# A change to a kernel

A Trainium2 kernel in raw Bass. Each change is traced through the code before it is run; then its result is given, and at the end why.

## The inputs

From the reference program:

~~~python
kernel_name = 'mk_audio_tower_d1_tok_aud1d768_r4_49bbab'
~~~

The reference program's inputs, by name, type and shape:

~~~text
x: float32 [8, 80000]
L0_tok_mel_filters: float32 [40, 51]
L0_tok_dct: float32 [13, 40]
L0_tok_w_proj: float32 [13, 192]
L0_tok_b_proj: float32 [192]
L0_attn_W_qkv: float32 [192, 576]
L0_attn_b_qkv: float32 [576]
L0_attn_W_gate: float32 [192, 192]
L0_attn_b_gate: float32 [192]
L0_attn_W_proj: float32 [192, 192]
L0_attn_b_proj: float32 [192]
L0_attn_ln_g: float32 [192]
L0_attn_ln_b: float32 [192]
L0_ffn_w_router: float32 [8, 192]
L0_ffn_expert_bias: float32 [8]
L0_ffn_Wg: float32 [8, 384, 192]
L0_ffn_Wu: float32 [8, 384, 192]
L0_ffn_Wd: float32 [8, 192, 384]
L0_ffn_sg: float32 [384, 192]
L0_ffn_su: float32 [384, 192]
L0_ffn_sd: float32 [192, 384]
~~~

## The kernel

This version passes the check below. Parts that the changes do not touch are left out, as marked.

~~~python
from contextlib import ExitStack
import numpy as np
import concourse.bass as bass
from concourse import mybir
F32 = mybir.dt.float32
F32R = mybir.dt.float32r
I32 = mybir.dt.int32
ACT = mybir.ActivationFunctionType
ALU = mybir.AluOpType
AX = mybir.AxisListType
P = 128
N_SEQ = 8
FRAME = 100
STEP = 160
N_TOK = 500
N_BLK = 4
BLK = N_TOK // N_BLK
D = 192
REST = D - P
# ... lines 20 to 25 left out
N_EXP = 8
F = 384
# ... lines 28 to 34 left out
TOP = 2
N_ROW = N_SEQ * N_BLK
N_ALL = N_SEQ * N_TOK
N_TILE = (TOP * N_ALL + N_EXP * (P - 1)) // P
N_META = 2
NOWHERE = 1 << 29
def at_least(engine, semaphore, value):
    if not isinstance(value, int) or value > 0:
        engine.wait_ge(semaphore, value)
def stand(engine, passed):
    engine.sem_inc(passed, 1)
def build(nc, frames, dft, mel2, dct, w_mfcc, b_tok, w_pack, b_qk_col, b_v, b_gate_col, ln_b_col, ln_g_col,
          b_proj, head_main, head_rest, exp_bias, w_up, w_down, out):
    with ExitStack() as ctx:
        def sb(name, shape, dt=F32):
            return ctx.enter_context(nc.sbuf_tensor(name, shape, dt))
        def sem(name):
            return ctx.enter_context(nc.semaphore(name))
        bank = [ctx.enter_context(nc.psum_tensor(f"bank{i}", [P, 512], F32)) for i in range(8)]
        h_all = sb("h_all", [BLK, N_SEQ, N_BLK, D])
        logits = sb("logits", [BLK, N_ROW, N_EXP])
        ident = sb("ident", [P, P])
        stage_up = sb("stage_up", [P, 2, 2 * F])
        stage_down = sb("stage_down", [P, N_CHUNK, D])
        stage_in = [sem("stage_in0"), sem("stage_in1")]
        x_dram = nc.dram_tensor("x_dram", (N_ALL, D), F32).ap()
        slots_dram = nc.dram_tensor("slots_dram", (N_TILE * P, D + N_META), F32).ap()
        y_dram = nc.dram_tensor("y_dram", (N_ALL * TOP, D), F32).ap()
        passed = sem("passed")
        loaded = sem("loaded")
        made = sem("made")
        def load_expert(sp, e, piece):
            if piece == 0:
                sp.dma_start(stage_up[:, 0, :], w_up[e, 0:P, :]).then_inc(stage_in[0], 16)
            else:
                sp.dma_start(stage_up[0:REST, 1, :], w_up[e, P:D, :]).then_inc(stage_in[1], 16)
                sp.dma_start(stage_up[REST:P, 1, :], w_up[e, P:D, :]).then_inc(stage_in[1], 16)
                sp.dma_start(stage_down[:], w_down[e]).then_inc(stage_in[1], 16)
        attn_stage(nc, passed, sem, bank, h_all, x_dram, slots_dram, logits, ident, made, loaded, load_expert,
                   frames, dft, mel2, dct, w_mfcc, b_tok, w_pack, b_qk_col, b_v, b_gate_col, ln_b_col, ln_g_col,
                   b_proj, head_main, head_rest)
        moe_stage(nc, passed, sem, bank, h_all, x_dram, slots_dram, y_dram, logits, ident, stage_up, stage_down,
                  stage_in, load_expert, exp_bias)
        final_stage(nc, sem, h_all, y_dram, out)
def attn_stage(nc, passed, sem, bank, h_all, x_dram, slots_dram, logits, ident, made, loaded, load_expert,
               frames, dft, mel2, dct, w_mfcc, b_tok, w_pack, b_qk_col, b_v, b_gate_col, ln_b_col, ln_g_col, b_proj, head_main,
               head_rest):
    with ExitStack() as ctx:
        def sb(name, shape, dt=F32):
            return ctx.enter_context(nc.sbuf_tensor(name, shape, dt))
# ... lines 85 to 130 left out
        with ExitStack() as tok_ctx:
# ... lines 132 to 144 left out
            bias_mm, bias_out, split_hi, split_lo = sem("bias_mm"), sem("bias_out"), sem("split_hi"), sem("split_lo")
            scaled, wide_b = sem("scaled"), sem("wide_b")
            N_SMALL = 16
            with nc.Block() as block:
                @block.sync
                def _(sp):
# ... lines 151 to 157 left out
                    sp.dma_start(pack_raw[0:REST, 1, :], w_pack[P:D, :]).then_inc(pack_in, 16)
                    sp.dma_start(pack_raw[REST:P, 1, :], w_pack[P:D, :]).then_inc(pack_in, 16)
# ... lines 160 to 166 left out
                    sp.dma_start(ln_g[0:REST, 1:2], ln_g_col[P:D, :]).then_inc(wts_in, 16)
                    sp.dma_start(ln_g[REST:P, 1:2], ln_g_col[P:D, :]).then_inc(wts_in, 16)
# ... lines 169 to 175 left out
                def _(pool):
                    nc.gpsimd.memset(ident[:], 0.0).then_inc(made, 1)
# ... lines 178 to 190 left out
                    nc.gpsimd.memset(qf[REST:P, 1, :], 0.0).then_inc(made, 1)
                    nc.gpsimd.memset(kh[REST:P, HEADS_MAIN:HEADS, :], 0.0).then_inc(made, 1)
# ... lines 193 to 195 left out
                    nc.gpsimd.memset(empty_slot[:, D:D + 1].bitcast(I32), NOWHERE).then_inc(made, 1)
# ... lines 197 to 252 left out
                def _(act):
# ... lines 254 to 274 left out
                    nc.scalar.mul(bgate_half[0:REST, 1:2], bgate[0:REST, 1:2], 0.5).then_inc(split_hi, 1)
                @block.vector
                def _(dve):
# ... lines 278 to 288 left out
                    with dve.Fori(0, N_SEQ) as n:
                        for pair in range(2):
                            dve.wait_ge(token_mm, 2 * n + pair + 1)
# ... lines 292 to 294 left out
                    for part in range(2):
                        dve.wait_ge(split_hi, part + 1)
                        nc.vector.tensor_tensor(pack_lo[:, part, :], pack_raw[:, part, :],
                                                pack_hi[:, part, :].bitcast(F32), ALU.subtract).then_inc(split_lo, 1)
# ... lines 299 to 302 left out
        t_hn, t_z, t_a, t_x = sem("t_hn"), sem("t_z"), sem("t_a"), sem("t_x")
# ... lines 304 to 322 left out
        with nc.Block() as block:
            @block.sync
            def _(sp):
                sp.sem_inc(x_stored, 16)
                sp.dma_start(slots_dram.rearrange("(t p) c -> p t c", p=P),
                             empty_slot[:].unsqueeze(1).broadcast_to((P, N_TILE, D + N_META))).then_inc(emptied, 16)
# ... lines 329 to 337 left out
            def _(pe):
# ... lines 339 to 371 left out
                def front_gate(n):
                    pe.wait_ge(lo_hn, 2 * n + 2)
                    project(bank[0], P, COL_G, hn_t).then_inc(mm_gk, 1)
                    project(bank[1], REST, COL_G + P, hn_t).then_inc(mm_gk, 1)
                def front_k(n):
                    pe.wait_ge(lo_z, 2 * n + 2)
                    project(bank[2], P, COL_K, z_t).then_inc(mm_gk, 1)
                    project(bank[3], REST, COL_K + P, z_t).then_inc(mm_gk, 1)
                def front_q(n):
# ... lines 381 to 383 left out
                    project(bank[1], REST, COL_Q + P, z_t).then_inc(mm_q, 1)
                    for pair in range(2):
                        pe.wait_ge(kg_done, 2 * n + pair + 1)
# ... lines 387 to 476 left out
                def turn(n, nxt):
# ... lines 478 to 505 left out
            def _(act):
                def hi_parts(src_main, src_rest, dst, ready, n, signal):
# ... lines 508 to 510 left out
                    nc.scalar.copy(dst[0:REST, 2, :], src_rest[0:REST, 0:N_TOK]).then_inc(signal, 1)
# ... lines 512 to 532 left out
                def head_rows(n, grp):
                    act.wait_ge(kf_done, 2 * n + (1 if grp == 1 else 2))
                    for h in range(grp * GRP, (grp + 1) * GRP):
# ... lines 536 to 538 left out
                        ins = nc.scalar.activation(kh[0:m, h, :], kf[0:m, half, :], ACT.Copy, scale=mask[:, j:j + 1])
# ... lines 540 to 544 left out
                def turn(n, nxt):
# ... lines 546 to 553 left out
                    if n is not None:
                        hi_parts(bank[4], bank[5], x_t, t_x, n, hi_x)
# ... lines 556 to 560 left out
                turn(None, 0)
                with act.Fori(0, N_SEQ - 1) as n:
                    turn(n, n + 1)
                turn(N_SEQ - 1, None)
            @block.vector
            def _(dve):
                LN_STEPS = 3
                LN_PER_SEQ = 3
                def norm_stats(src, which):
# ... lines 570 to 573 left out
                    stand(dve, passed)
# ... lines 575 to 578 left out
                    stand(dve, passed)
# ... lines 580 to 588 left out
                def lo_parts(src_main, src_rest, dst, hi_ready, n, signal):
# ... lines 590 to 593 left out
                    nc.vector.tensor_tensor(dst[REST:P, 2, :], src_rest[0:REST, 0:N_TOK], dst[0:REST, 2, :].bitcast(F32),
# ... lines 595 to 597 left out
                def norm_h_apply(n, which):
                    at_least(dve, t_hn, 2 * n)
                    norm_apply(lambda t: h_all[:, n, t, :], hn, which, hn_done)
                def norm_hn_stats(n, which):
                    dve.wait_ge(hn_done, n + 1)
                    stand(dve, passed)
                    norm_stats(lambda t: hn[:, t, :], which + 1)
                def norm_hn_apply(n, which):
                    at_least(dve, t_z, 2 * n)
                    norm_apply(lambda t: hn[:, t, :], z, which + 1, z_done)
                pieces = [norm_h_stats, norm_h_apply, norm_hn_stats, norm_hn_apply]
                def normalize(n, t):
# ... lines 610 to 615 left out
                    nc.vector.tensor_tensor(attn[:, t, :].rearrange("p (h e) -> p h e", e=DH), o[:, :, 0:DH],
                                            rden[:].unsqueeze(2).broadcast_to((BLK, HEADS, DH)),
                                            ALU.mult).then_inc(attn_done, 1)
                def attention(n, nxt, which):
                    for g in range(N_SC):
                        if g % 2 == 0:
                            dve.wait_ge(scores_done, n * N_SC + g + 1)
                            nc.vector.tensor_tensor(probs[:, g % 3, :].rearrange("p (j l) -> p j l", j=GRP),
                                                    bank[4][0:BLK, 0:GRP * BLK].rearrange("p (j l) -> p j l", j=GRP),
                                                    causal[:].unsqueeze(1).broadcast_to((BLK, GRP, BLK)),
# ... lines 626 to 631 left out
                def attention_out(n):
                    lo_parts(bank[4], bank[5], a_t, hi_a, n, lo_a)
                    dve.wait_ge(hb_done, n + 1)
                    for pair in range(2):
                        dve.wait_ge(mm_proj, 2 * n + pair + 1)
                        ts = slice(2 * pair, 2 * pair + 2)
                        nc.vector.tensor_tensor(h_all[:, n, ts, :],
                                                bank[6 + pair][0:BLK, 0:2 * D].rearrange("p (t d) -> p t d", t=2),
# ... lines 640 to 664 left out
                def front_q(n):
# ... lines 666 to 672 left out
                    for pair in range(2):
                        dve.wait_ge(mm_v, 2 * n + pair + 1)
                        for t in (2 * pair, 2 * pair + 1):
                            ins = nc.vector.tensor_tensor(
                                v_aug[:, t, :, 0:DH],
                                bank[2 + pair][0:BLK, (t % 2) * D:(t % 2 + 1) * D].rearrange("p (h e) -> p h e", e=DH),
                                bv_bc[:].rearrange("p (h e) -> p h e", e=DH), ALU.add)
                        ins.then_inc(v_done, 1)
                def front_state(n):
                    for half, (dst, heads, mask, m) in enumerate([
                            (state, HEADS_MAIN, hm_main, P), (state_r, HEADS - HEADS_MAIN, hm_rest, REST)]):
                        dve.wait_ge(mm_kv, 2 * n + half + 1)
                        for t in range(N_BLK - 1):
                            ins = nc.vector.tensor_tensor(
# ... lines 687 to 689 left out
                                mask[:].unsqueeze(2).broadcast_to((m, heads, VA)), ALU.mult)
                        ins.then_inc(masked, 1)
                    for t in range(1, N_BLK - 1):
# ... lines 693 to 696 left out
                        ins2 = nc.vector.tensor_tensor(state_r[0:REST, t + 1, :], state_r[0:REST, t + 1, :],
                                                       state_r[0:REST, t, :], ALU.add)
# ... lines 699 to 702 left out
                def turn(n, nxt):
                    if n is None:
                        for piece in pieces:
                            piece(nxt, 0)
# ... lines 707 to 710 left out
                    if n is not None:
                        attention_out(n)
                        dve.wait_ge(h_done, 2 * n + 2)
                        stand(dve, passed)
# ... lines 715 to 724 left out
                    if n is not None:
                        dve.wait_ge(mm_rt, n + 1)
                        nc.vector.tensor_copy(logits[:, bass.ds(n * N_BLK, N_BLK), :],
# ... lines 728 to 732 left out
                turn(None, 0)
                with dve.Fori(0, N_SEQ - 1) as n:
                    turn(n, n + 1)
                turn(N_SEQ - 1, None)
            @block.gpsimd
            def _(pool):
# ... lines 739 to 741 left out
                def attention(n, nxt):
                    for g in range(1, N_SC, 2):
# ... lines 744 to 747 left out
                        nc.gpsimd.tensor_tensor(p3, p3, causal[:].unsqueeze(1).broadcast_to((BLK, GRP, BLK)),
                                                ALU.mult).then_inc(probs_pool, 1)
                def residual(n):
                    at_least(pool, h_done, 2 * n)
                    nc.gpsimd.tensor_tensor(hb[:], h_all[:, n, :, :],
                                            bproj_bc[:].unsqueeze(1).broadcast_to((BLK, N_BLK, D)),
                                            ALU.add).then_inc(hb_done, 1)
                def turn(n, nxt):
# ... lines 756 to 764 left out
                turn(None, 0)
                with pool.Fori(0, N_SEQ - 1) as n:
                    turn(n, n + 1)
                turn(N_SEQ - 1, None)
def moe_stage(nc, passed, sem, bank, h_all, x_dram, slots_dram, y_dram, logits, ident, stage_up, stage_down,
              stage_in, load_expert, exp_bias):
    SHARED = N_EXP
# ... lines 772 to 777 stand in the diff
        up_hi = sb("up_hi", [P, N_EXP + 1, 2, 2 * F], F32R)
# ... lines 779 to 795 stand in the diff
        ones = sb("ones", [BLK, BLK])
        tile_start = sb("tile_start", [BLK, N_ROW])
        tile_no = sb("tile_no", [1, N_TILE])
        row = sb("row", [BLK, N_ROW])
        row2 = sb("row2", [BLK, N_ROW])
# ... lines 801 to 807 stand in the diff
        RANK = 4
        above = silu[0:BLK, 0:RANK * N_EXP * N_EXP].rearrange("p (r e j) -> p r e j", r=RANK, e=N_EXP)
        equal = prod[0:BLK, 0:RANK * N_EXP * N_EXP].rearrange("p (r e j) -> p r e j", r=RANK, e=N_EXP)
        n_tiles = sb("n_tiles", [BLK, N_EXP])
        first_tile = sb("first_tile", [BLK, N_EXP])
        last_tile = sb("last_tile", [BLK, N_EXP])
        tile_expert_f = sb("tile_expert_f", [1, N_TILE])
        tile_expert = sb("tile_expert", [1, N_TILE], I32)
        slot = sb("slot", [BLK, TOP, N_ROW])
        meta = sb("meta", [BLK, N_ROW, TOP, N_META])
        bias_in, consts = sem("bias_in"), sem("consts")
        split_hi = [sem("split_hi_0"), sem("split_hi_1")]
# ... lines 820 to 836 stand in the diff
            return weights[:, bass.ds(e, 1), :, :].rearrange("p o f c -> p (o f) c")
        def split_lo_by(engine, ops, e, n, piece):
            engine.wait_ge(split_hi[piece], n + 1)
            stand(engine, passed)
            up = ops.tensor_tensor(up_part(up_lo, e, piece), stage_up[:, piece, :],
                                   up_part(up_hi, e, piece).bitcast(F32), ALU.subtract)
            if piece == 0:
                up.then_inc(split_lo[0], 1)
            else:
                ops.tensor_tensor(down_part(down_lo, e), stage_down[:], down_part(down_hi, e).bitcast(F32),
                                  ALU.subtract).then_inc(split_lo[1], 1)
# ... lines 848 to 931 stand in the diff
                nc.gpsimd.memset(earlier[:], 1.0).then_inc(consts, 1)
                nc.gpsimd.memset(before[:], 1.0).then_inc(consts, 1)
                nc.gpsimd.memset(ones[:], 1.0).then_inc(consts, 1)
                nc.gpsimd.iota(tile_start[:], pattern=[[P, N_ROW]], base=0, channel_multiplier=0,
                               allow_small_or_imprecise_dtypes=True).then_inc(consts, 1)
                nc.gpsimd.iota(tile_no[:], pattern=[[1, N_TILE]], base=0, channel_multiplier=0,
                               allow_small_or_imprecise_dtypes=True).then_inc(consts, 1)
                nc.gpsimd.iota(meta[:, :, :, 0].bitcast(I32), pattern=[[TOP * BLK, N_ROW], [1, TOP]], base=0,
                               channel_multiplier=TOP).then_inc(consts, 1)
                pool.wait_ge(consts, 7)
                nc.gpsimd.affine_select(out=earlier[:], in_=earlier[:], compare_op=ALU.is_ge, fill=0.0, base=-1,
# ... lines 943 to 1000 stand in the diff
                    for which, (b, signal) in enumerate([(G, mm_g), (U, mm_u)]):
                        c = slice(which * F, (which + 1) * F)
                        o = bank[b[par]][:, 0:F]
                        nc.tensor.matmul(o, x_t[:, par, 0, :], up_hi[:, e, 0, c], start=True, stop=False)
                        nc.tensor.matmul(o, x_t[:, par, 0, :], up_lo[:, e, 0, c], start=False, stop=False)
                        nc.tensor.matmul(o, x_t[:, par, 1, :], up_hi[:, e, 0, c], start=False, stop=False)
                        nc.tensor.matmul(o, x_t[:, par, 2, :], up_hi[:, e, 1, c], start=False, stop=False)
                        nc.tensor.matmul(o, x_t[:, par, 2, :], up_lo[:, e, 1, c], start=False, stop=True
                                         ).then_inc(signal, 1)
                def transpose_h(i):
                    at_least(pe, lo_h, i)
                    pe.wait_ge(prod_done, i + 1)
                    for f in range(N_CHUNK):
                        mm = nc.tensor.transpose(bank[H][:, f * P:(f + 1) * P], prod[:, f * P:(f + 1) * P], ident[:])
                    mm.then_inc(t_h, 1)
                def down(i, par, e, shared):
                    pe.wait_ge(lo_h, i + 1)
                    if shared:
                        at_least(pe, added, i - 1)
                    else:
                        pe.wait_ge(y_ready, i - CARRY + 1)
                    o = bank[Y[par]][:, 0:D]
# ... lines 1023 to 1026 left out
                                              stop=(f == N_CHUNK - 1))
                    mm.then_inc(mm_y, 1)
                def expert_of(i, kind):
                    if kind != "routed":
                        return SHARED
                    return pe.value_load(tile_expert[0:1, bass.ds(i - CARRY, 1)], min_val=0, max_val=N_EXP - 1)
                def start_pair(i, kind):
# ... lines 1034 to 1046 stand in the diff
                pe.wait_ge(consts, 9)
                pe.wait_ge(counts_in, 1)
                flat = lambda a: a.rearrange("p r e -> p (r e)")
                nc.tensor.matmul(bank[X][0:BLK, 0:N_ROW * N_EXP], before[:], flat(chosen[:]), start=True, stop=False,
                                 skip_group_check=True)
                nc.tensor.matmul(bank[X][0:BLK, 0:N_ROW * N_EXP], ones[:], flat(prefix[:, 1]), start=False, stop=True,
                                 skip_group_check=True)
                nc.tensor.matmul(bank[H][0:BLK, 0:N_EXP], ones[:], prefix[:, 1, N_ROW - 1, :], start=True, stop=False)
                nc.tensor.matmul(bank[H][0:BLK, 0:N_EXP], ones[:], chosen[:, N_ROW - 1, :], start=False, stop=True
                                 ).then_inc(counted, 1)
                pe.wait_ge(split_lo[0], 1)
                pe.wait_ge(split_lo[1], 1)
                pe.wait_ge(routed, 1)
                transpose_x(0, 0, 0, "shared")
                def before_routed():
                    for piece in range(2):
                        pe.wait_ge(split_lo[piece], N_EXP + 1)
                def after_change():
                    pe.wait_ge(added, CARRY)
                over_tiles(pe, step, start_pair=start_pair, before_routed=before_routed, after_change=after_change)
                transpose_h(ALL_TILES - 1)
                down(ALL_TILES - 1, 1, expert_of(ALL_TILES - 1, "routed"), False)
            @block.scalar
            def _(act):
                def split_hi_of(e, n, piece):
                    act.wait_ge(stage_in[piece], (16, 48)[piece] * n + (16, 48)[piece])
                    stand(act, passed)
                    if piece == 0:
                        nc.scalar.copy(up_part(up_hi, e, 0), stage_up[:, 0, :]).then_inc(split_hi[0], 1)
                    else:
                        nc.scalar.copy(up_part(up_hi, e, 1), stage_up[:, 1, :])
                        nc.scalar.copy(down_part(down_hi, e), stage_down[:]).then_inc(split_hi[1], 1)
                def hi_of_x(i, par):
                    at_least(act, mm_u, i - 1)
# ... lines 1081 to 1087 stand in the diff
                        nc.scalar.copy(hid_hi[:], bank[H][:, 0:F].rearrange("p (f t) -> p f t", f=N_CHUNK)
                                       ).then_inc(hi_h, 1)
                    if following:
                        hi_of_x(i + 1, par ^ 1)
                    act.wait_ge(mm_g, i + 1)
# ... lines 1093 to 1104 stand in the diff
                nc.scalar.activation(scores[:], scores[:], ACT.Exp).then_inc(soft_exp, 1)
                for n, e in enumerate([SHARED, 0]):
# ... lines 1107 to 1117 stand in the diff
                def then(ins):
                    done[0] += 1
                    ins.then_inc(order, 1)
                    dve.wait_ge(order, done[0])
                wide = lambda r: r.unsqueeze(2).broadcast_to((BLK, N_ROW, N_EXP))
                per_row = lambda a: a.unsqueeze(1).broadcast_to((BLK, N_ROW, N_EXP))
                then(nc.vector.tensor_reduce(row[:], logits[:], axis=AX.X, op=ALU.max))
                nc.vector.tensor_tensor(scores[:], logits[:], wide(row[:]), ALU.subtract).then_inc(soft_in, 1)
                dve.wait_ge(soft_exp, 1)
                then(nc.vector.tensor_reduce(row[:], scores[:], axis=AX.X, op=ALU.add))
# ... lines 1128 to 1131 left out
                dve.wait_ge(consts, 9)
                for c in range(N_ROW // RANK):
                    rows = slice(c * RANK, (c + 1) * RANK)
                    for r in range(RANK):
                        mine = picks[:, c * RANK + r, :].unsqueeze(2).broadcast_to((BLK, N_EXP, N_EXP))
                        other = picks[:, c * RANK + r, :].unsqueeze(1).broadcast_to((BLK, N_EXP, N_EXP))
# ... lines 1138 to 1141 left out
                    then(nc.vector.tensor_tensor(pair3(equal), pair3(equal), earlier[:].rearrange(
                        "p e j -> p (e j)").unsqueeze(1).broadcast_to((BLK, RANK, N_EXP * N_EXP)), ALU.mult))
                    then(nc.vector.tensor_tensor(pair3(above), pair3(above), pair3(equal), ALU.add))
                    then(nc.vector.tensor_reduce(chosen[:, rows, :], above, axis=AX.X, op=ALU.add))
                then(nc.vector.tensor_scalar(chosen[:], chosen[:], TOP - 0.5, None, ALU.is_lt))
                nc.vector.memset(prefix[:, :, 0, :], 0.0)
                then(nc.vector.tensor_copy(prefix[:, 0, 1:N_ROW, :], chosen[:, 0:N_ROW - 1, :]))
                now, dist = 0, 1
                while dist < N_ROW:
                    nc.vector.tensor_copy(prefix[:, 1 - now, 0:dist, :], prefix[:, now, 0:dist, :])
                    then(nc.vector.tensor_tensor(prefix[:, 1 - now, dist:N_ROW, :], prefix[:, now, dist:N_ROW, :],
                                                 prefix[:, now, 0:N_ROW - dist, :], ALU.add))
                    now, dist = 1 - now, 2 * dist
                assert now == 1
                nc.vector.tensor_copy(row[:, 0:1], row[:, 0:1]).then_inc(counts_in, 1)
                then(nc.vector.tensor_tensor(picks[:], chosen[:], scores[:], ALU.mult))
                then(nc.vector.tensor_reduce(row[:], picks[:], axis=AX.X, op=ALU.add))
# ... lines 1159 to 1163 left out
                then(nc.vector.tensor_tensor(filled, last_tile[:].unsqueeze(2).broadcast_to((BLK, N_EXP, N_ROW)),
                                             tile_start[:].unsqueeze(1).broadcast_to((BLK, N_EXP, N_ROW)), ALU.is_gt))
                then(nc.vector.tensor_reduce(n_tiles[:], filled, axis=AX.X, op=ALU.add))
                then(nc.vector.tensor_tensor(above[:, 0], earlier[:],
                                             n_tiles[:].unsqueeze(1).broadcast_to((BLK, N_EXP, N_EXP)), ALU.mult))
                then(nc.vector.tensor_reduce(first_tile[:], above[:, 0], axis=AX.X, op=ALU.add))
                then(nc.vector.tensor_tensor(last_tile[:], first_tile[:], n_tiles[:], ALU.add))
                then(nc.vector.tensor_tensor(over, tile_no[:].unsqueeze(2).broadcast_to((1, N_TILE, N_EXP)),
                                             last_tile[0:1, :].unsqueeze(1).broadcast_to((1, N_TILE, N_EXP)), ALU.is_ge))
                then(nc.vector.tensor_reduce(tile_expert_f[:], over, axis=AX.X, op=ALU.add))
                then(nc.vector.tensor_scalar(tile_expert[:], tile_expert_f[:], float(N_EXP - 1), None, ALU.min))
                then(nc.vector.tensor_scalar(first_tile[:], first_tile[:], float(P), None, ALU.mult))
                then(nc.vector.tensor_tensor(scores[:], bank[X][0:BLK, 0:N_ROW * N_EXP].rearrange(
                    "p (r e) -> p r e", e=N_EXP), per_row(first_tile[:]), ALU.add))
                then(nc.vector.tensor_tensor(chosen[:], scores[:], chosen[:], ALU.mult))
                then(nc.vector.tensor_reduce(slot[:, 1, :], chosen[:], axis=AX.X, op=ALU.max))
                then(nc.vector.tensor_reduce(row[:], chosen[:], axis=AX.X, op=ALU.add))
                then(nc.vector.tensor_tensor(slot[:, 0, :], row[:], slot[:, 1, :], ALU.subtract))
                then(nc.vector.tensor_tensor(scores[:], scores[:], wide(slot[:, 1, :]), ALU.is_equal))
                then(nc.vector.tensor_tensor(scores[:], scores[:], picks[:], ALU.mult))
                then(nc.vector.tensor_tensor(picks[:], picks[:], scores[:], ALU.subtract))
                nc.vector.tensor_reduce(meta[:, :, 0, 1], picks[:], axis=AX.X, op=ALU.add)
                nc.vector.tensor_reduce(meta[:, :, 1, 1], scores[:], axis=AX.X, op=ALU.add).then_inc(routed, 1)
                def lo_of_x(i, par):
                    dve.wait_ge(hi_x, i + 1)
                    nc.vector.tensor_tensor(x_t[:, par, 1, :], bank[X][:, 0:P], x_t[:, par, 0, :].bitcast(F32),
                                            ALU.subtract)
                    nc.vector.tensor_tensor(x_t[REST:P, par, 2, :], bank[X][0:REST, P:2 * P],
                                            x_t[0:REST, par, 2, :].bitcast(F32), ALU.subtract).then_inc(lo_x, 1)
                def lo_of_h(i):
                    dve.wait_ge(hi_h, i + 1)
# ... lines 1195 to 1201 stand in the diff
                        lo_of_x(i + 1, par ^ 1)
                    dve.wait_ge(silu_done, i + 1)
                    dve.wait_ge(mm_u, i + 1)
                    at_least(dve, t_h, i)
                    nc.vector.tensor_tensor(prod[:], silu[:], bank[U[par]][:, 0:F], ALU.mult).then_inc(prod_done, 1)
                    if prev == "shared":
                        dve.wait_ge(mm_y, i)
                        h = h_rows[:, i - 1, :]
                        nc.vector.tensor_tensor(h, bank[Y[par ^ 1]][0:BLK, 0:D], h, ALU.add).then_inc(added, 1)
                lo_of_x(0, 0)
                over_tiles(dve, step, split_piece=lambda e, piece: split_lo_by(dve, nc.vector, e, e + 1, piece))
                lo_of_h(ALL_TILES - 1)
def final_stage(nc, sem, h_all, y_dram, out):
    with ExitStack() as ctx:
        y = ctx.enter_context(nc.sbuf_tensor("y_picks", [BLK, N_SEQ, N_BLK, TOP, D], F32))
        y_in = [sem(f"y_in{s}") for s in range(N_SEQ)]
        half_sum, summed, stored = sem("half_sum"), sem("summed"), sem("stored")
        with nc.Block() as block:
            @block.sync
            def _(sp):
                for s in range(N_SEQ):
                    rows = y_dram[s * N_TOK * TOP:(s + 1) * N_TOK * TOP, :]
                    sp.dma_start(y[:, s], rows.rearrange("(t p w) d -> p t w d", p=BLK, w=TOP)).then_inc(y_in[s], 16)
# ... lines 1225 to 1238 left out
def lay_out(x, L0_tok_mel_filters, L0_tok_dct, L0_tok_w_proj, L0_tok_b_proj, L0_attn_W_qkv, L0_attn_b_qkv,
# ... lines 1240 to 1245 left out
    dft = np.concatenate([window * np.cos(angle), -window * np.sin(angle)], axis=1).astype(np.float32)
    head_of = np.arange(P)[:, None] // DH
    return {
        "frames": x.reshape(N_SEQ, N_TOK, STEP)[:, :, :FRAME].transpose(2, 0, 1),
        "dft": dft,
        "mel2": np.concatenate([L0_tok_mel_filters.T, L0_tok_mel_filters.T], axis=0),
# ... lines 1252 to 1254 left out
        "w_pack": np.concatenate([L0_attn_W_qkv, L0_attn_W_gate, L0_attn_W_proj, L0_ffn_w_router.T], axis=1),
# ... lines 1256 to 1262 left out
        "head_rest": (head_of[:REST] == np.arange(HEADS - HEADS_MAIN)[None, :]).astype(np.float32),
        "exp_bias": L0_ffn_expert_bias,
        "w_up": np.concatenate([
            np.concatenate([L0_ffn_Wg, L0_ffn_sg[None]], axis=0).transpose(0, 2, 1),
            np.concatenate([L0_ffn_Wu, L0_ffn_su[None]], axis=0).transpose(0, 2, 1)], axis=2),
        "w_down": np.concatenate([L0_ffn_Wd, L0_ffn_sd[None]], axis=0).transpose(0, 2, 1).reshape(
            N_EXP + 1, N_CHUNK, P, D).transpose(0, 2, 1, 3),
    }
def kernel(**inputs):
# ... lines 1272 to 1276 left out
    for name in _IN_ORDER:
        a = np.ascontiguousarray(laid[name])
        arrays[f"in_{name}"] = a
        args.append(nc.dram_tensor(f"in_{name}", a.shape, mybir.dt.from_np(a.dtype), kind="ExternalInput").ap())
    out = nc.dram_tensor("out_dram", (N_SEQ, N_TOK, D), F32, kind="ExternalOutput").ap()
# ... lines 1282 to 1284 left out
~~~

## The check

Each version is built for the chip and then run in the instruction-level simulator with its race detector on. The run must end, and the outputs must be finite and agree with the reference within bounds. A version can fail by a data race, a semaphore race, a deadlock, NaN or inf, wrong values, a read of memory that it has not written, or a refusal by the build. The simulator fills memory that was never written with NaN and refuses most reads of bytes that still belong to an earlier tile.

## Change 1, to the kernel above

~~~diff
--- before.py
+++ after.py
@@ -772,6 +772,7 @@
     CARRY = N_ROW
     ALL_TILES = N_ROW + N_TILE
     X, H, Y, G, U = 0, 1, (2, 3), (4, 5), (6, 7)
+    RING = 4
     with ExitStack() as ctx:
         def sb(name, shape, dt=F32):
             return ctx.enter_context(nc.sbuf_tensor(name, shape, dt))
@@ -779,17 +780,17 @@
         up_lo = sb("up_lo", [P, N_EXP + 1, 2, 2 * F], F32R)
         down_hi = sb("down_hi", [P, N_EXP + 1, N_CHUNK, D], F32R)
         down_lo = sb("down_lo", [P, N_EXP + 1, N_CHUNK, D], F32R)
-        x_in = sb("x_in", [P, 2, D])
+        x_in = sb("x_in", [P, RING, D])
         x_t = sb("xm_t", [P, 2, 3, P], F32R)
         silu = sb("silu", [P, F])
         prod = sb("prod", [P, F])
         hid_hi = sb("hid_hi", [P, N_CHUNK, P], F32R)
         hid_lo = sb("hid_lo", [P, N_CHUNK, P], F32R)
-        y_out = sb("y_out", [P, 2, D])
+        y_out = stage_up[:].rearrange("p a c -> p (a c)")[:, 0:RING * D].rearrange("p (m d) -> p m d", d=D)
         slot_meta = sb("slot_meta", [P, N_TILE, N_META])
-        y_row = sb("y_row", [P, 2], I32)
-        send = sb("send", [BLK, 2, TOP, D + N_META])
-        send_to = sb("send_to", [BLK, 2, TOP], I32)
+        y_row = sb("y_row", [P, RING], I32)
+        send = sb("send", [BLK, RING, TOP, D + N_META])
+        send_to = sb("send_to", [BLK, RING, TOP], I32)
         bias_bc = sb("bias_bc", [BLK, N_EXP])
         earlier = sb("earlier", [BLK, N_EXP, N_EXP])
         before = sb("before", [BLK, BLK])
@@ -801,7 +802,7 @@
         scores = sb("scores", [BLK, N_ROW, N_EXP])
         picks = sb("picks", [BLK, N_ROW, N_EXP])
         chosen = sb("chosen", [BLK, N_ROW, N_EXP])
-        work = sb("work", [BLK, N_TILE * N_EXP])
+        work = x_in[0:BLK, :, :].rearrange("p m d -> p (m d)")[:, 0:N_TILE * N_EXP]
         prefix = work[:, 0:2 * N_ROW * N_EXP].rearrange("p (a r e) -> p a r e", a=2, e=N_EXP)
         filled = work[:, 0:N_EXP * N_ROW].rearrange("p (e r) -> p e r", e=N_EXP)
         over = work[0:1, :].rearrange("p (t e) -> p t e", e=N_EXP)
@@ -820,17 +821,17 @@
         split_lo = [sem("split_lo_0"), sem("split_lo_1")]
         soft_in, soft_exp, counts_in, counted, order, routed = (sem("soft_in"), sem("soft_exp"), sem("counts_in"),
                                                                 sem("counted"), sem("order"), sem("routed"))
-        x_loaded = [sem("x_loaded0"), sem("x_loaded1")]
+        x_loaded = [sem(f"x_loaded{m}") for m in range(RING)]
         t_x, hi_x, lo_x, mm_g, mm_u = sem("m_t_x"), sem("m_hi_x"), sem("m_lo_x"), sem("mm_g"), sem("mm_u")
         silu_done, prod_done, t_h, hi_h, lo_h, mm_y = (sem("silu_done"), sem("prod_done"), sem("t_h"), sem("hi_h"),
                                                        sem("lo_h"), sem("mm_y"))
         added = sem("added")
         y_ready = sem("y_ready")
-        y_sent = [sem("y_sent0"), sem("y_sent1")]
-        send_in = [sem("send_in0"), sem("send_in1")]
+        y_sent = [sem(f"y_sent{m}") for m in range(RING)]
+        send_in = [sem(f"send_in{m}") for m in range(RING)]
         rows_set = sem("rows_set")
         marked = sem("marked")
-        x_sent = [sem("x_sent0"), sem("x_sent1")]
+        x_sent = [sem(f"x_sent{m}") for m in range(RING)]
         def up_part(weights, e, part):
             return weights[:, bass.ds(e, 1), part, :].rearrange("p o c -> p (o c)")
         def down_part(weights, e):
@@ -848,84 +849,81 @@
         def over_tiles(engine, step, split_piece=None, start_pair=lambda i, kind: None, before_routed=None,
                        after_change=None):
             S, R = "shared", "routed"
+            assert RING == 4 and RING * N_EXP == CARRY and ALL_TILES % RING == 2
             step(0, 0, 0, S, None, S)
             step(1, 0, 1, S, S, S)
-            step(2, 1, 0, S, S, S)
-            assert 4 * N_EXP == CARRY
+            step(2, 0, 2, S, S, S)
             with engine.Fori(1, N_EXP) as e:
                 for piece in range(2):
                     if split_piece:
                         split_piece(e, piece)
-                    start_pair(4 * e - 1 + 2 * piece, S)
-                    step(4 * e - 1 + 2 * piece, 2 * e - 1 + piece, 1, S, S, S)
-                    step(4 * e + 2 * piece, 2 * e + piece, 0, S, S, S)
-            step(CARRY - 1, CARRY // 2 - 1, 1, S, S, R)
+                    step(4 * e - 1 + 2 * piece, e - 1 + piece, (3, 1)[piece], S, S, S)
+                    step(4 * e + 2 * piece, e, (0, 2)[piece], S, S, S)
+            step(CARRY - 1, CARRY // 4 - 1, 3, S, S, R)
             if before_routed:
                 before_routed()
-            step(CARRY, CARRY // 2, 0, R, S, R)
+            step(CARRY, CARRY // 4, 0, R, S, R)
             if after_change:
                 after_change()
-            step(CARRY + 1, CARRY // 2, 1, R, R, R)
-            step(CARRY + 2, CARRY // 2 + 1, 0, R, R, R)
-            with engine.Fori(CARRY // 2 + 1, ALL_TILES // 2 - 1) as q:
-                start_pair(2 * q + 1, R)
-                step(2 * q + 1, q, 1, R, R, R)
-                step(2 * q + 2, q + 1, 0, R, R, R)
-            step(ALL_TILES - 1, ALL_TILES // 2 - 1, 1, R, R, None)
+            for i in range(CARRY + 1, CARRY + 5):
+                step(i, i // 4, i % 4, R, R, R)
+            with engine.Fori(CARRY // 4 + 1, ALL_TILES // 4) as q:
+                for m in (1, 3):
+                    start_pair(4 * q + m, R)
+                    step(4 * q + m, q, m, R, R, R)
+                    step(4 * q + m + 1, q + m // 3, (m + 1) % 4, R, R, R)
+            step(ALL_TILES - 1, ALL_TILES // 4, 1, R, R, None)
         with nc.Block() as block:
             @block.sync
             def _(sp):
                 sp.dma_start(bias_bc[:], exp_bias.partition_broadcast(BLK)).then_inc(bias_in, 16)
-                def load_x(i, par, shared, k):
-                    at_least(sp, t_x, i - 1)
+                def load_x(i, m, shared, k):
+                    at_least(sp, t_x, i - RING + 1)
                     stand(sp, passed)
                     if shared:
-                        sp.dma_start(x_in[0:BLK, par, :], x_dram[bass.ds(i * BLK, BLK), :]).then_inc(x_loaded[par], 16)
+                        sp.dma_start(x_in[0:BLK, m, :], x_dram[bass.ds(i * BLK, BLK), :]).then_inc(x_loaded[m], 16)
                     else:
-                        sp.dma_start(x_in[:, par, :], slots_dram[bass.ds(k * P, P), 0:D]).then_inc(x_loaded[par], 16)
-                def load_send(j, half, par):
-                    at_least(sp, x_sent[par], 32 * half)
+                        sp.dma_start(x_in[:, m, :], slots_dram[bass.ds(k * P, P), 0:D]).then_inc(x_loaded[m], 16)
+                def load_send(j, turn, m):
+                    at_least(sp, x_sent[m], 32 * turn)
                     stand(sp, passed)
                     for pick in range(TOP):
-                        sp.dma_start(send[:, par, pick, 0:D], x_dram[bass.ds(j * BLK, BLK), :]).then_inc(
-                            send_in[par], 16)
-                def load_slots(k, par):
-                    load_x(CARRY + k, par, False, k)
+                        sp.dma_start(send[:, m, pick, 0:D], x_dram[bass.ds(j * BLK, BLK), :]).then_inc(send_in[m], 16)
+                def load_slots(k, m):
+                    load_x(CARRY + k, m, False, k)
                     sp.dma_start(slot_meta[:, bass.ds(k, 1), :],
-                                 slots_dram[bass.ds(k * P, P), D:D + N_META].unsqueeze(1)).then_inc(x_loaded[par], 16)
-                sp.wait_ge(consts, 1)
-                load_x(0, 0, True, 0)
-                load_x(1, 1, True, 1)
-                load_send(0, 0, 0)
-                load_send(1, 0, 1)
-                for e in (0, 1):
-                    for piece in range(2):
-                        sp.wait_ge(split_lo[piece], e + 1)
-                        load_expert(sp, e, piece)
-                load_x(2, 0, True, 0)
-                load_x(3, 1, True, 0)
+                                 slots_dram[bass.ds(k * P, P), D:D + N_META].unsqueeze(1)).then_inc(x_loaded[m], 16)
+                def next_expert(e, n, piece):
+                    sp.wait_ge(split_lo[piece], n)
+                    stand(sp, passed)
+                    load_expert(sp, e, piece)
+                for j in range(RING):
+                    load_send(j, 0, j)
+                for piece in range(2):
+                    next_expert(0, 1, piece)
+                sp.wait_ge(routed, 1)
+                for i in range(RING):
+                    load_x(i, i, True, 0)
+                for piece in range(2):
+                    next_expert(1, 2, piece)
                 with sp.Fori(1, N_EXP) as e:
                     for piece in range(2):
-                        load_x(4 * e + 2 * piece, 0, True, 0)
-                        load_x(4 * e + 2 * piece + 1, 1, True, 0)
-                        load_send(4 * e - 2 + 2 * piece, 2 * e - 1 + piece, 0)
-                        load_send(4 * e - 1 + 2 * piece, 2 * e - 1 + piece, 1)
-                        sp.wait_ge(split_lo[piece], e + 2)
-                        stand(sp, passed)
-                        load_expert(sp, e + 1, piece)
-                load_send(N_ROW - 2, N_ROW // 2 - 1, 0)
-                load_send(N_ROW - 1, N_ROW // 2 - 1, 1)
-                for par in range(2):
-                    sp.wait_ge(x_sent[par], 32 * (N_ROW // 2))
-                load_slots(0, 0)
-                load_slots(1, 1)
-                with sp.Fori(1, N_TILE // 2) as q:
-                    load_slots(2 * q, 0)
-                    load_slots(2 * q + 1, 1)
-                for par in range(2):
-                    sp.wait_ge(y_sent[par], 16 * (N_TILE // 2))
-                sp.wait_ge(stage_in[0], 16 * (N_EXP + 2))
-                sp.wait_ge(stage_in[1], 48 * (N_EXP + 2))
+                        for m in (2 * piece, 2 * piece + 1):
+                            load_x(4 * e + m, m, True, 0)
+                        for m in (2 * piece, 2 * piece + 1):
+                            load_send(4 * e + m, e, m)
+                        next_expert(e + 1, e + 2, piece)
+                for m in range(RING):
+                    sp.wait_ge(x_sent[m], 32 * (N_ROW // RING))
+                for k in range(RING):
+                    load_slots(k, k)
+                with sp.Fori(1, N_TILE // RING) as q:
+                    for m in range(RING):
+                        load_slots(RING * q + m, m)
+                for k in range(N_TILE // RING * RING, N_TILE):
+                    load_slots(k, k % RING)
+                for m in range(RING):
+                    sp.wait_ge(y_sent[m], 16 * len(range(m, N_TILE, RING)))
             @block.gpsimd
             def _(pool):
                 nc.gpsimd.memset(x_in[:], 0.0).then_inc(consts, 1)
@@ -943,58 +941,60 @@
                                         pattern=[[1, N_EXP], [-1, N_EXP]], channel_multiplier=0).then_inc(consts, 1)
                 nc.gpsimd.affine_select(out=before[:], in_=before[:], compare_op=ALU.is_ge, fill=0.0, base=-1,
                                         pattern=[[1, BLK]], channel_multiplier=-1).then_inc(consts, 1)
-                def send_block(j, half, par):
-                    at_least(pool, x_sent[par], 32 * half)
+                def send_block(j, turn, m):
+                    at_least(pool, x_sent[m], 32 * turn)
                     stand(pool, passed)
-                    nc.gpsimd.tensor_copy(send_to[:, par, :], slot[:, :, j]).then_inc(marked, 1)
-                    pool.wait_ge(send_in[par], 32 * half + 32)
+                    nc.gpsimd.tensor_copy(send_to[:, m, :], slot[:, :, j]).then_inc(marked, 1)
+                    pool.wait_ge(send_in[m], 32 * turn + 32)
                     stand(pool, passed)
-                    nc.gpsimd.tensor_copy(send[:, par, :, D:D + N_META].bitcast(I32),
+                    nc.gpsimd.tensor_copy(send[:, m, :, D:D + N_META].bitcast(I32),
                                           meta[:, j, :, :].bitcast(I32)).then_inc(marked, 1)
                     pool.wait_ge(marked, 2 * j + 2)
                     stand(pool, passed)
                     for pick in range(TOP):
                         nc.gpsimd.indirect_dma_start(
-                            out=slots_dram, out_offset=bass.IndirectOffsetOnAxis(ap=send_to[:, par, pick:pick + 1], axis=0),
-                            in_=send[:, par, pick, :], in_offset=None, bounds_check=N_TILE * P - 1,
-                            oob_is_err=False).then_inc(x_sent[par], 16)
+                            out=slots_dram, out_offset=bass.IndirectOffsetOnAxis(ap=send_to[:, m, pick:pick + 1], axis=0),
+                            in_=send[:, m, pick, :], in_offset=None, bounds_check=N_TILE * P - 1,
+                            oob_is_err=False).then_inc(x_sent[m], 16)
                 for n, e in enumerate([SHARED, 0]):
                     for piece in range(2):
                         split_lo_by(pool, nc.gpsimd, e, n, piece)
                 pool.wait_ge(routed, 1)
-                send_block(0, 0, 0)
-                send_block(1, 0, 1)
-                with pool.Fori(1, N_ROW // 2) as q:
-                    send_block(2 * q, q, 0)
-                    send_block(2 * q + 1, q, 1)
-                def send_y(k, half, par):
+                for j in range(RING):
+                    send_block(j, 0, j)
+                with pool.Fori(1, N_ROW // RING) as q:
+                    for m in range(RING):
+                        send_block(RING * q + m, q, m)
+                def send_y(k, turn, m):
                     pool.wait_ge(t_x, CARRY + k + 1)
-                    at_least(pool, y_sent[par], 16 * half)
+                    at_least(pool, y_sent[m], 16 * turn)
                     stand(pool, passed)
-                    nc.gpsimd.tensor_copy(y_row[:, par:par + 1], slot_meta[:, bass.ds(k, 1), 0].bitcast(I32)
+                    nc.gpsimd.tensor_copy(y_row[:, m:m + 1], slot_meta[:, bass.ds(k, 1), 0].bitcast(I32)
                                           ).then_inc(rows_set, 1)
                     pool.wait_ge(rows_set, k + 1)
                     pool.wait_ge(y_ready, k + 3)
                     stand(pool, passed)
                     nc.gpsimd.indirect_dma_start(
-                        out=y_dram, out_offset=bass.IndirectOffsetOnAxis(ap=y_row[:, par:par + 1], axis=0),
-                        in_=y_out[:, par, :], in_offset=None, bounds_check=N_ALL * TOP - 1,
-                        oob_is_err=False).then_inc(y_sent[par], 16)
-                send_y(0, 0, 0)
-                send_y(1, 0, 1)
-                with pool.Fori(1, N_TILE // 2) as q:
-                    send_y(2 * q, q, 0)
-                    send_y(2 * q + 1, q, 1)
+                        out=y_dram, out_offset=bass.IndirectOffsetOnAxis(ap=y_row[:, m:m + 1], axis=0),
+                        in_=y_out[:, m, :], in_offset=None, bounds_check=N_ALL * TOP - 1,
+                        oob_is_err=False).then_inc(y_sent[m], 16)
+                for k in range(RING):
+                    send_y(k, 0, k)
+                with pool.Fori(1, N_TILE // RING) as q:
+                    for m in range(RING):
+                        send_y(RING * q + m, q, m)
+                for k in range(N_TILE // RING * RING, N_TILE):
+                    send_y(k, k // RING, k % RING)
             @block.tensor
             def _(pe):
-                def transpose_x(i, half, par, kind):
+                def transpose_x(i, turn, m, kind):
                     if kind == "shared":
-                        pe.wait_ge(x_loaded[par], 16 * half + 16)
+                        pe.wait_ge(x_loaded[m], 16 * turn + 16)
                     else:
-                        pe.wait_ge(x_loaded[par], 32 * (half - CARRY // 2) + 32 + 16 * (CARRY // 2))
+                        pe.wait_ge(x_loaded[m], 32 * turn + 32 - 16 * (CARRY // RING))
                     at_least(pe, lo_x, i)
-                    nc.tensor.transpose(bank[X][:, 0:P], x_in[:, par, 0:P], ident[:])
-                    nc.tensor.transpose(bank[X][0:REST, P:2 * P], x_in[:, par, P:D], ident[:]).then_inc(t_x, 1)
+                    nc.tensor.transpose(bank[X][:, 0:P], x_in[:, m, 0:P], ident[:])
+                    nc.tensor.transpose(bank[X][0:REST, P:2 * P], x_in[:, m, P:D], ident[:]).then_inc(t_x, 1)
                 def gate_up(i, par, e):
                     pe.wait_ge(lo_x, i + 1)
                     at_least(pe, prod_done, i - 1)
@@ -1034,13 +1034,14 @@
                     if kind == "routed":
                         experts.extend(expert_of(i + k, kind) for k in (-1, 0, 1))
                 experts = []
-                def step(i, half, par, kind, prev, following):
+                def step(i, turn, m, kind, prev, following):
+                    par = m % 2
                     before_e, e = experts[0:2] if experts else (expert_of(i - 1, prev), expert_of(i, kind))
                     del experts[0:len(experts) - 2 if len(experts) > 2 else 2]
                     if prev:
                         transpose_h(i - 1)
                     if following:
-                        transpose_x(i + 1, half + par, par ^ 1, following)
+                        transpose_x(i + 1, turn + m // 3, (m + 1) % 4, following)
                     gate_up(i, par, e)
                     if prev:
                         down(i - 1, par ^ 1, before_e, prev == "shared")
@@ -1081,7 +1082,8 @@
                     act.wait_ge(t_x, i + 1)
                     nc.scalar.copy(x_t[:, par, 0, :], bank[X][:, 0:P])
                     nc.scalar.copy(x_t[0:REST, par, 2, :], bank[X][0:REST, P:2 * P]).then_inc(hi_x, 1)
-                def step(i, half, par, kind, prev, following):
+                def step(i, turn, m, kind, prev, following):
+                    par = m % 2
                     if prev:
                         act.wait_ge(t_h, i)
                         at_least(act, mm_y, i - 1)
@@ -1093,12 +1095,12 @@
                     at_least(act, prod_done, i)
                     nc.scalar.activation(silu[:], bank[G[par]][:, 0:F], ACT.Silu).then_inc(silu_done, 1)
                     if prev == "routed":
-                        output(i - 1, half - 1 + par - CARRY // 2, par ^ 1)
-                def output(i, pair, par):
-                    at_least(act, y_sent[par], 16 * pair)
+                        output(i - 1, turn - (m == 0) - CARRY // RING, (m - 1) % RING)
+                def output(i, turn, m):
+                    at_least(act, y_sent[m], 16 * turn)
                     act.wait_ge(mm_y, i + 1)
                     stand(act, passed)
-                    nc.scalar.activation(y_out[:, par, :], bank[Y[par]][:, 0:D], ACT.Copy,
+                    nc.scalar.activation(y_out[:, m, :], bank[Y[m % 2]][:, 0:D], ACT.Copy,
                                          scale=slot_meta[:, bass.ds(i - CARRY, 1), 1]).then_inc(y_ready, 1)
                 act.sem_inc(y_ready, 2)
                 act.wait_ge(soft_in, 1)
@@ -1107,11 +1109,16 @@
                     for piece in range(2):
                         split_hi_of(e, n, piece)
                 hi_of_x(0, 0)
-                over_tiles(act, step, split_piece=lambda e, piece: split_hi_of(e, e + 1, piece))
+                def before_routed():
+                    act.wait_ge(stage_in[0], 16 * (N_EXP + 2))
+                    act.wait_ge(stage_in[1], 48 * (N_EXP + 2))
+                    for piece in range(2):
+                        act.wait_ge(split_lo[piece], N_EXP + 1)
+                over_tiles(act, step, before_routed=before_routed, split_piece=lambda e, piece: split_hi_of(e, e + 1, piece))
                 act.wait_ge(t_h, ALL_TILES)
                 act.wait_ge(mm_y, ALL_TILES - 1)
                 nc.scalar.copy(hid_hi[:], bank[H][:, 0:F].rearrange("p (f t) -> p f t", f=N_CHUNK)).then_inc(hi_h, 1)
-                output(ALL_TILES - 1, N_TILE // 2 - 1, 1)
+                output(ALL_TILES - 1, (N_TILE - 1) // RING, (N_TILE - 1) % RING)
             @block.vector
             def _(dve):
                 done = [0]
@@ -1195,7 +1202,8 @@
                     nc.vector.tensor_tensor(hid_lo[:], bank[H][:, 0:F].rearrange("p (f t) -> p f t", f=N_CHUNK),
                                             hid_hi[:].bitcast(F32), ALU.subtract).then_inc(lo_h, 1)
                 h_rows = h_all[:].rearrange("p s t d -> p (s t) d")
-                def step(i, half, par, kind, prev, following):
+                def step(i, turn, m, kind, prev, following):
+                    par = m % 2
                     if prev:
                         lo_of_h(i - 1)
                     if following:
~~~

### Trace

1. Hunks in order.
- RING = 4 is added.
- x_in, y_row, send and send_to go from 2 to 4 slots. y_out becomes a view of stage_up, and work a view of x_in.
- x_loaded, y_sent, send_in and x_sent become four semaphores each.
- over_tiles is recounted with (turn, m).
- The sync loads are reordered: the `consts` wait goes, a `routed` wait comes, and the final stage_in waits go.
- Pool sends run in fours, with a tail.
- PE transposes get new counts.
- ScalarE gets before_routed and new output arguments.
- VectorE only derives par from m.

2. Constants. N_ROW = 32 and N_TILE = 9016 // 128 = 70, so ALL_TILES = 102. 102 % 4 = 2 and 4 * 8 = 32, so the assert holds.

3. Does the SBUF total still fit? In bytes per partition:
- up_hi and up_lo 110592, down_hi and down_lo 41472, h_all 24576: 176640.
- logits 1024, ident 512, stage_up 6144, stage_down 2304: 186624.
- x_in 3072, x_t 3072, silu, prod, hid_hi and hid_lo 6144: 198912.
- slot_meta 560, y_row 16, send 6208, send_to 32: 205728.
- bias_bc 32, earlier 256, before and ones 1000, tile_start 128, tile_no 280, row and row2 256: 207680.
- scores, picks and chosen 3072, three small tensors 96, tile_expert_f and tile_expert 560, slot 256, meta 512: 212176.

The Trainium skill, on its SBUF page, gives 224 KiB less 16 KiB of descriptor scratch, which is about 208 KiB. That leaves about 650 bytes. Rounding each tensor to 32 bytes adds about 80. It fits, narrowly.

4. View sizes. work needs 560 of the 768 elements in x_in. y_out needs 4 * 192 = 768 elements, which is exactly stage_up[:, 0, :].

5. Can work collide with the pool memset of x_in or with the loads? The memset is the first of the nine `consts` increments, and VectorE runs `dve.wait_ge(consts, 9)` before it first writes prefix. PE reads prefix before `counted`. The wait on `counted` would be in the omitted 1159-1163, lines the diff leaves untouched. The loads wait for `sp.wait_ge(routed, 1)`, raised by VectorE's last reduction after the chained reads of filled and over. That replaces the dropped `sp.wait_ge(consts, 1)` transitively. Work covers only partitions 0 to 124, so rows 125 to 127 stay zero for shared transposes.

6. Can y_out overwrite live staging? Expert loads are SHARED, 0, 1, then 2..8 from the loop: ten. stage_in[0] ends at 160 = 16 * (N_EXP + 2), and stage_in[1] at 480. Splits are SHARED and 0 on pool and 1..7 on VectorE: nine. ScalarE's before_routed waits for 160, 480 and split_lo 9 ahead of step 32, while the first output is in step 33. Every earlier write and read of that half is closed by those waits.

7. over_tiles by hand.
- Steps 0, 1, 2 have turn 0.
- e = 1: (3,0,3), (4,1,0), (5,1,1), (6,1,2).
- e = 7: (27,6,3), (28,7,0), (29,7,1), (30,7,2). Then (31,7,3) and (32,8,0).
- Static: (33,8,1), (34,8,2), (35,8,3), (36,9,0).
- q = 9: (37,9,1), (38,9,2), (39,9,3), (40,10,0). q = 24 ends at (100,25,0), then (101,25,1).

No tile is skipped or doubled, and m % 2 equals i % 2.

8. Expert values on PE. start_pair loads i-1, i, i+1. The first step takes two and deletes one, and the second takes the remaining two and empties the list. Two pairs per trip therefore work. The four static steps find the list empty and load their own. value_load calls rise from 11 to 18; whether registers run short cannot be read from the printed lines.

9. x ring. load_x(i) waits t_x i - 3, meaning tile i - 4 is transposed. Shared loads give each x_loaded 8 * 16 = 128. Tile 32 waits 32 * 8 + 32 - 128 = 160, which is both DMAs of load_slots(0, 0). Tile 101 waits 32 * 25 + 32 - 128 = 704 = 128 + 18 * 32. The next turn's DMAs on a given semaphore start only after the transpose that needed its full count, so no partial counts of two turns mix.

10. Could sync and the splits lock each other? For expert 1, sync has loaded tiles 0..3 first, so steps 0..2 run. In trip e, tiles 4e and 4e + 1 are loaded before next_expert(e + 1, e + 2, 0). That needs the split ahead of step 4e - 1, which needs tiles up to 4e - 1 only. Piece 1 needs steps 4e - 1 and 4e, hence tile 4e + 1, already loaded. Loads 4e + 2 and 4e + 3 wait t_x 4e - 1 and 4e, both reachable. At e = 7 the last load waits split_lo 9, which split 7 supplies. At the start, load_expert(0) is issued before the `routed` wait, so pool can finish split 0 and reach its sends. ScalarE's wait before step 32 depends on sync, pool and VectorE work that needs nothing from ScalarE's later steps.

11. Send ring. Two loads raise send_in[m] by 32 and two scatters raise x_sent[m] by 32. Block j = 4q + m waits x_sent 32q before rewriting send_to, send_in 32q + 32, then marked 2j + 2. The meta columns lie outside 0:D. The last turn is 7, and sync waits 256 on all four before reading slots_dram. The DMA page of the skill says queues give no completion order; these are full completion counts.

12. Output ring. Step 33 calls output(32, 0, 0), and step 36 calls output(35, 9 - 1 - 8 = 0, 3). Step 37 calls output(36, 1, 0), which waits y_sent[0] 16 from send_y(0). Step 101 calls output(100, 17, 0), and the tail is output(101, 17, 1). send_y(k) waits y_ready k + 3, which is two seeds plus k + 1 outputs. PE's `i - CARRY + 1` still covers the output of tile i - 2 on the same Y bank. Subtracting the Python bool acts as 0 or 1.

13. Tails. Both load_slots and send_y loops cover k = 4..67, then 68 and 69 with slots 0 and 1. The final y_sent waits are 16 * 18, 18, 17, 17, matching the sends. slot_meta is indexed by k, not by ring slot, and pool reads it after t_x CARRY + k + 1, behind a complete x_loaded.

14. Operands. send, send_to and y_row stay in SBUF for GpSimd. y_out is written by ScalarE from PSUM as before. The indirect DMA source y_out[:, m, :] is still [P, D] rows with a dense inner run. No PSUM bank gains an accessor.

15. Weighing. No wait count, slot or alias fails. The riskiest access is ScalarE's write of y_out over stage_up, closed by `act.wait_ge(stage_in[0], 16 * (N_EXP + 2))` and the split_lo wait at N_EXP + 1. What remains open is the narrow margin and the register count on PE. The forecast is that the version should pass.

Verdict before the run: it passes the check (chance of passing: 84 in 100).

### Result

The version passed the check.

## Why change 1 passed

A near version failed with a data race:

~~~text
RaceCondition: Single-core race (core 0)
WRITE(y_row) without proper synchronization with prior op READ(y_row) that updates y_sent3 to 16, but this WRITE only waited on y_sent3 >= 0.
Prior Instruction I-2136 :  PL DMACopy out=[dt.float32@y_dram_set:[[192, 8000], [1, 192]]] in=[dt.float32@stage_up_set+576:[[1536, 128], [1, 192]], dt.int32@y_row_set+3:[[4, 128], [1, 1]], R[Pool_val_7999_2134]] queue=qPoolDynamic mode=Copy oob_is_err=False cce_op=AluOpType.bypass single_packet=False ant_dge_precooked=False  update:S[y_sent3]+=16
Current Instruction I-2139 :  PL TensorCopy out=[dt.int32@y_row_set+3:[[4, 128], [1, 1]]] in=[dt.int32@slot_meta_set+2:[[140, 128], [2, 1]]]  update:S[rows_set]++1
~~~

From that version to this one:

~~~diff
--- before.py
+++ after.py
@@ -966,5 +966,5 @@
                     for m in range(RING):
                         send_block(RING * q + m, q, m)
-                def send_y(k, turn, par):
+                def send_y(k, turn, m):
                     pool.wait_ge(t_x, CARRY + k + 1)
                     at_least(pool, y_sent[m], 16 * turn)
~~~

The easy place to break is slot reuse in the Pool output ring: `y_row[:, m:m + 1]` is rewritten while an earlier scatter may still be reading it. In this version `def send_y(k, turn, m)` binds the slot, so `send_y(k, 0, k)` gives k = 0..3 the slots 0..3, each needing no wait. The first reuse, k = 4 with turn 1, waits for `y_sent[0]` at 16, the full increment of k = 0's scatter. k = 69 waits for `y_sent[1]` at 272, after seventeen earlier sends.

The near version called the parameter `par` while the body used `m`. Python then took the enclosing function's `m`, left at 3 by the `for m in range(RING)` of the send_block loop. The first four sends therefore all used slot 3 with turn 0. The message shows it: I-2136 reads `y_row_set+3` and `stage_up_set+576`, which is 3 * 192. I-2139, the next tile's copy (`slot_meta_set+2`, so k = 1), writes `y_row_set+3` having waited only on `y_sent3 >= 0`.

The deciding rule comes from the message and the code: a write over a scatter's index column must be ordered after that scatter's completion, here by a wait for its completion count. The skill's DMA page says data has landed only at the full 16.

The trace in hindsight. The forecast was right. Steps 12 and 13 decided it for this ring: they match turns, slots and y_sent counts from tile 32 to tile 101. They follow y_out reuse by ScalarE, however, and do not trace Pool's own rewrite of y_row or how `m` is bound inside send_y, the one place the near version broke. The pass settles the two open doubts, the narrow margin of step 3 and the register count of step 8, for this build only; a chip was not run. Step 5 rested on left-out lines for the wait on `counted`.

To carry over. When a ring is widened and a slot parameter renamed, check that every name in the helper's body is a parameter of that helper and not a loop variable left over in the enclosing function; then check each slot's first reuse against its completion count.
